# Edge-unit reduction: stacking four tiles' slot sums per PSUM quadrant through a shifted one-hot layout, with matching slot constants and a single window product

A Trainium2 kernel in raw Bass, reviewed for correctness before it was run.

## The reference

~~~python
import numpy as np
import jax
import jax.numpy as jnp
def _softmax(x, axis=-1):
    return jax.nn.softmax(x, axis=axis)
def _gelu(x):
    return jax.nn.gelu(x, approximate=True)
def _silu(x):
    return jax.nn.silu(x)
def _sigmoid(x):
    return jax.nn.sigmoid(x)
def _layernorm(x, axis=-1, eps=1e-05):
    m = jnp.mean(x, axis=axis, keepdims=True)
    v = jnp.var(x, axis=axis, keepdims=True)
    return (x - m) / jnp.sqrt(v + eps)
def _scatter_add(tgt, idx, src, axis=0):
    return tgt.at[idx].add(src)
def _segment_sum(src, seg, n):
    return jax.ops.segment_sum(src, seg, n)
kernel_name = 'mk_gnn_resnorm_d1_gnn_r8_f7e9a5'
def setup_inputs(seed: int=0):
    np.random.seed(seed)
    _w = jnp.asarray
    def _rec_inputs():
        import jax
        import jax.numpy as jnp
        _gk = jax.random.key(seed)
        x = -0.000202 + 1 * jax.random.normal(jax.random.fold_in(_gk, 1), (12500, 64), jnp.float32)
        src = jax.random.randint(jax.random.fold_in(_gk, 2), (400000,), 0, 12500, jnp.int32)
        dst = jax.random.randint(jax.random.fold_in(_gk, 3), (400000,), 0, 12500, jnp.int32)
        _o = jnp.argsort(dst, stable=True)
        src = src[_o]
        dst = dst[_o]
        edge_attr_64 = -8.16379e-05 + 0.999858 * jax.random.normal(jax.random.fold_in(_gk, 12), (400000, 64), jnp.float32)
        edge_weight1 = jax.random.uniform(jax.random.fold_in(_gk, 13), (400000, 1), jnp.float32, 0.0, 0.999999)
        return (x, src, dst, edge_attr_64, edge_weight1)
    x, src, dst, edge_attr_64, edge_weight1 = _rec_inputs()
    def _L0_gnn_setup():
        import jax, jax.numpy as jnp
        import numpy as np
        N_SRC = 12500
        N_DST = 12500
        N_EDGES = 200000
        HID = 64
        key = jax.random.key(seed)
        ks = jax.random.split(key, 7)
        feat_src = jax.random.normal(ks[0], (N_SRC, HID), dtype=jnp.float32)
        review_feat = jax.random.normal(ks[1], (N_EDGES, HID), dtype=jnp.float32)
        edge_w = jax.random.uniform(ks[2], (N_EDGES, 1), dtype=jnp.float32)
        bound = float(np.sqrt(6.0 / (HID + HID)))
        node_w = jax.random.uniform(ks[3], (HID, HID), dtype=jnp.float32, minval=-bound, maxval=bound)
        review_w = jax.random.uniform(ks[4], (HID, HID), dtype=jnp.float32, minval=-bound, maxval=bound)
        src_idx = jax.random.randint(ks[5], (N_EDGES,), 0, N_SRC, dtype=jnp.int32)
        dst_idx = jax.random.randint(ks[6], (N_EDGES,), 0, N_DST, dtype=jnp.int32)
        return {'feat_src': feat_src, 'review_feat': review_feat, 'edge_w': edge_w, 'node_w': node_w, 'review_w': review_w, 'src_idx': src_idx, 'dst_idx': dst_idx}
    _L0_gnn_all = _L0_gnn_setup()
    _L0_gnn_in = {k: v for k, v in _L0_gnn_all.items() if k in ('node_w', 'review_w')}
    del _L0_gnn_all
    return {'x': x, 'src': src, 'dst': dst, 'edge_attr_64': edge_attr_64, 'edge_weight1': edge_weight1, 'L0_gnn_node_w': _L0_gnn_in['node_w'], 'L0_gnn_review_w': _L0_gnn_in['review_w']}
def reference(x, src, dst, edge_attr_64, edge_weight1, L0_gnn_node_w, L0_gnn_review_w):
    import jax
    import jax.numpy as jnp
    def _L0_gnn_ref(feat_src, review_feat, edge_w, node_w, review_w, src_idx, dst_idx):
        import jax, jax.numpy as jnp
        import numpy as np
        N_SRC = 12500
        N_DST = 12500
        N_EDGES = 200000
        HID = 64
        h = feat_src @ node_w.T
        rf = review_feat @ review_w.T
        m = (h[src_idx] + rf) * edge_w
        return jax.ops.segment_sum(m, dst_idx, num_segments=N_DST)
    x = _layernorm(x + _L0_gnn_ref(x, edge_attr_64, edge_weight1, L0_gnn_node_w, L0_gnn_review_w, src, dst), axis=-1)
    return x
_drawn_inputs = setup_inputs
def setup_inputs(seed=0):
    import zlib
    import numpy as np
    out = dict(_drawn_inputs(seed))
    spreads = {}
    factors = {}
    for name, (base, spread) in spreads.items():
        noise = np.random.default_rng([zlib.crc32(name.encode()), seed]).standard_normal(out[name].shape)
        drawn = base * np.exp(spread * noise) if base else spread * noise
        out[name] = jnp.asarray(drawn.astype(out[name].dtype))
    for name, factor in factors.items():
        out[name] = (out[name] * factor).astype(out[name].dtype)
    return out
~~~

## The kernel before

This version passed the check below.

Parts that the change does not touch are left out, as marked.

~~~python
from collections import namedtuple
from contextlib import ExitStack
import concourse.bass as bass
from concourse import mybir
ALU = mybir.AluOpType
ACT = mybir.ActivationFunctionType
F32 = mybir.dt.float32
F16 = mybir.dt.float16
F32R = mybir.dt.float32r
I32 = mybir.dt.int32
U32 = mybir.dt.uint32
AX_X = mybir.AxisListType.X
P = 128
LO_BITS = 7
TILES = 25
CHUNK_SLOTS = 2
PARTS = 5
PART_BUFS = 3
WIN = 128
WIN_SHIFT = 7
GT = 18
HOT_BUFS = 3
W_HIGH = -(1 << 12)
SPAN = 7
UT = 16
SLOTS = 4
BATCH = 4
CYCLE = 16
UNITS = 116
STEPS = (2, 1, 2, 1, 2, 2, 1, 2, 1, 2)
LATE_UNITS = 4
PAD = 32
BEGUN = 2
FAR = -1000.0
LN_EPS = 1e-5
def build(nc, x, src, dst, attr, weight, node_w, review_w, out):
    NODES, F = x.shape
    EDGES = src.shape[0]
    CHUNK = P * TILES
    ALL_CHUNKS = EDGES // CHUNK
    GROUP = GT * P
    UNIT = UT * P
    COUNTED_FROM = UNITS * UNIT
    COUNTED = (EDGES - COUNTED_FROM) // P
    GROUPS = (COUNTED - 1) // GT + 1
    GT0 = COUNTED - (GROUPS - 1) * GT
    PER_PART = TILES // PARTS
    NS = GT * SPAN
    HI = (NODES - 1) // P + 1
    HALF = HI * SPAN // 2
    EVEN = HALF + HALF % 2
    KEYS = HALF + EVEN
    ROUND_GROUPS = len(STEPS)
    ROUNDS = (GROUPS - 1) // ROUND_GROUPS - 1
    BT = BATCH * UT
    BATCHES = UNITS // BATCH
    QUADS = P // PAD
    BLOCKS_U = UT // QUADS
    assert EDGES == ALL_CHUNKS * CHUNK and 2 * F == P
    assert sum(STEPS) == CYCLE and CYCLE == 4 * BATCH and SLOTS == BATCH and UNITS % BATCH == 0
    assert GROUPS - 1 == (ROUNDS + 1) * ROUND_GROUPS and UNITS == (ROUNDS + 1) * CYCLE + LATE_UNITS
    assert GT0 >= HOT_BUFS and GT % HOT_BUFS == 0 and UNITS <= P and GROUPS <= P
    assert TILES == PARTS * PER_PART and WIN == 1 << WIN_SHIFT and P == 1 << LO_BITS
    assert HI % 2 == 0 and EVEN <= 512 and HI * SPAN <= 2048 and NS <= P and ALL_CHUNKS <= P
    MAX_WINDOWS = (NODES - 1) // WIN + 1
    ALL_WINDOWS = MAX_WINDOWS * ALL_CHUNKS
    late_rows = range(((UNITS - LATE_UNITS) * UNIT * NODES // EDGES - WIN) // P,
                      (UNITS * UNIT * NODES // EDGES + 2 * WIN) // P + 1)
    LATE_NODES = (late_rows[0] * P, (late_rows[-1] + 1) * P)
    J = 8
# ... lines 71 to 73 left out
    BLOCKS = len(blocks)
    late = [b for b, (h, _) in enumerate(blocks) if h in late_rows]
    early = [b for b in range(BLOCKS) if b not in late]
    ACT_BLOCKS = len(early) // 2 + 1
    assert late_rows[-1] + 1 < NODES // P and late_rows[0] > 0
    BY_P = NODES // P
    G_DST_DMAS = 1 + (GT - 1) // GT0 + 1
    with ExitStack() as ctx:
        def sb(name, shape, dt=F32):
            return ctx.enter_context(nc.sbuf_tensor(name, shape, dt))
        def ps(name, shape, dt=F32):
            return ctx.enter_context(nc.psum_tensor(name, shape, dt))
        def sem(name):
            return ctx.enter_context(nc.semaphore(name))
        sums = sb("sums", [P, NODES + WIN])
        rows = sb("rows", [P, SLOTS, UT, 2 * F])
        stage = [sb(f"stage{b}", [BT, 2, P], I32) for b in range(2)]
        stage_w = [sb(f"stage_w{b}", [BT, P]) for b in range(2)]
        unit_src = sb("unit_src", [BT, P])
        unit_rel = sb("unit_rel", [BT, P])
        unit_first = sb("unit_first", [BT, 1])
        first_at = sb("first_at", [BT, 2, BATCH * BLOCKS_U])
        first_mask = sb("first_mask", [BT, 2, BATCH * BLOCKS_U])
        quad_of = sb("quad_of", [BT, P])
        all_ones = sb("all_ones", [BT, P])
        part_i = sb("part_i", [P, 2], I32)
        part_f = sb("part_f", [P, 3])
        src_cols = sb("src_cols", [P, BATCH, BT], I32)
        rel_cols = sb("rel_cols", [P, BATCH, 2, BT])
        slot_dst = sb("slot_dst", [P, BATCH, BATCH * BLOCKS_U])
        unit_hot = [sb(f"unit_hot{b}", [P, UT, PAD]) for b in range(2)]
        slot_hot = [sb(f"slot_hot{b}", [P, BLOCKS_U, WIN]) for b in range(2)]
        unit_slots = [sb(f"unit_slots{b}", [P, BLOCKS_U * 2 * F]) for b in range(2)]
        x_tab = sb("x_tab", [P, HI, F])
        counts = sb("counts", [P, HI, NS])
        g_idx = sb("g_idx", [GT, 2, P], I32)
        g_w = sb("g_w", [GT, P])
        g_attr = sb("g_attr", [P, GT, F])
        hi_lo = sb("hi_lo", [GT, 2, P], I32)
        tile_first = sb("tile_first", [GT, 1])
        KEY, LO, REL, W_LOW, W_TOP, W0 = range(6)
        packed = sb("packed", [GT, W0, P])
        cols = sb("cols", [P, W0 + 1, GT])
        slot_rel = sb("slot_rel", [NS, 1])
        slot_no = sb("slot_no", [NS, 1])
        spread = sb("spread", [GT, NS])
        hot_key = [sb(f"hot_key{b}", [P, KEYS], F32R) for b in range(HOT_BUFS)]
        hot_lo = [sb(f"hot_lo{b}", [P, 2, P], F32R) for b in range(HOT_BUFS)]
        hot_rel = sb("hot_rel", [P, GT, SPAN])
        x_sums = sb("x_sums", [P, NS])
        attr_sums = sb("attr_sums", [P, NS])
        fold = sb("fold", [P, F])
        slot_rows = sb("slot_rows", [NS, 2 * F])
        slot_scatter = sb("slot_scatter", [NS, WIN])
        column = sb("column", [P, WIN])
        count16 = sb("count16", [P, KEYS], F16)
        ident = sb("ident", [P, P])
# ... lines 131 to 134 left out
        room = counts[:, :, :].rearrange("p h n -> p (h n)")
        def part(at, np_, shape, dt=F32):
            size = 1
            for n in shape:
                size *= n
            flat = room[0:np_, at:at + size]
# ... lines 141 to 147 left out
        at, u_lo_hi = part(at, UNITS, [2, UT])
        at, u_wide = part(at, UNITS, [2, UT])
        at, u_bad = part(at, UNITS, [1, 8])
        at, u_last = part(at, UNITS, [1, 1])
# ... lines 152 to 155 left out
        at, calm = part(at, 1, [4, LATE_UNITS])
        assert at <= HI * NS
        chunk_rows = rows[:, :, :, :].rearrange("p s t f -> p (s t f)")[:, 0:CHUNK_SLOTS * TILES * 2 * F].rearrange(
            "p (s t f) -> p s t f", s=CHUNK_SLOTS, t=TILES)
        at, dst_i = part(0, ALL_CHUNKS, [1, CHUNK], I32)
# ... lines 161 to 170 left out
        at, dst_sb = part(at, P, [CHUNK_SLOTS, TILES], I32)
        at, w_sb = part(at, P, [CHUNK_SLOTS, TILES])
        at, dst_left = part(at, P, [1, TILES])
        at, scatter = part(at, P, [PART_BUFS, PER_PART * WIN])
        assert at <= HI * NS
        w_both = sb("w_both", [F, 2 * F])
        w_t = sb("w_t", [2 * F, 2 * F])
        w_mean = sb("w_mean", [2 * F, 1])
        x_total = sb("x_total", [P, HI])
        size = 2 * J * F
        square = room[:, 0:size].rearrange("p (b j f) -> p b j f", b=2, j=J)
        var, std, rstd = (room[:, size + n * HI:size + (n + 1) * HI] for n in range(3))
        unit_ps = ps("unit_ps", [P, BLOCKS_U * 2 * F])
        count_ps = [ps(f"count_ps{b}", [P, 2, 512]) for b in range(2)]
        x_sums_ps = ps("x_sums_ps", [P, 512])
        attr_ps = ps("attr_ps", [P, 512])
        turn_ps = ps("turn_ps", [P, 512])
        table_ps, row_ps, w_t_ps = count_ps[0][:, 0, :], count_ps[0][:, 1, :], count_ps[1][:, 1, :]
        out_ps = [count_ps[b][:, :, :].rearrange("p a (j f) -> p (a j) f", f=2 * F) for b in range(2)]
        slot_rows_ps = x_sums_ps[0:NS, P:P + 2 * F]
        slot_window_ps = turn_ps[:, 256:256 + WIN]
        unit_window_ps = turn_ps[:, 384:384 + WIN]
        batch_ps = attr_ps[:, P:P + 3 * BT]
        first_ps = attr_ps[:, P + 3 * BT:P + 3 * BT + BATCH * BLOCKS_U]
        window_ps = unit_ps
        REL_COL = (W0 + 1) * GT
        g_dst_loaded = sem("g_dst_loaded")
        u_dst_loaded = sem("u_dst_loaded")
        w_loaded = sem("w_loaded")
        x_tab_loaded = sem("x_tab_loaded")
        pool_made = sem("pool_made")
        masks_made = sem("masks_made")
        consts_ready = sem("consts_ready")
        dve_step = sem("dve_step")
        col_ready = sem("col_ready")
        rows_turned = sem("rows_turned")
        tables_ready = sem("tables_ready")
# ... lines 208 to 217 left out
        gathered = [sem(f"gathered{s}") for s in range(SLOTS)]
        unit_hot_made = sem("unit_hot_made")
        slot_hot_made = sem("slot_hot_made")
        unit_summed = sem("unit_summed")
        unit_copied = sem("unit_copied")
        unit_multiplied = sem("unit_multiplied")
        added = sem("added")
# ... lines 225 to 317 left out
        def _(sp):
# ... lines 319 to 349 left out
            for c in range(2):
                load_batch(batch_at(0, c))
            sp.dma_start(u_dst, dst[0:COUNTED_FROM].rearrange("(u t e) -> u t e", t=UT, e=P)).then_inc(u_dst_loaded, 16)
            sp.dma_start(g_dst[1:GROUPS, :, :], dst[COUNTED_FROM + GT0 * P:EDGES].rearrange(
                "(g t e) -> g t e", t=GT, e=P)).then_inc(g_dst_loaded, 16)
# ... lines 355 to 371 left out
            with sp.Else():
                for s in range(SLOTS):
                    sp.wait_ge(attr_landed[s], 16)
                    sp.wait_ge(gathered[s], 16 * UT)
                sp.dma_start(dst_i[:, 0, :], dst.rearrange("(c e) -> c e", e=CHUNK)).then_inc(chunk_dst_loaded, 16)
                each_chunk(sp, load_chunk)
# ... lines 378 to 391 left out
        def _(pool):
            def gather_unit(unit):
                s, c = unit.i % SLOTS, unit.i // BATCH
                pool.wait_ge(src_ready, unit.b + 1)
                if not isinstance(unit.u, int) or unit.u >= SLOTS:
                    pool.wait_ge(unit_summed, unit.u - SLOTS + 1 + BEGUN)
                pool.sem_inc(gathers_begun, 1)
                for t in range(UT):
                    k = unit.i % BATCH * UT + t
                    pool.indirect_dma_start(
                        out=rows[:, s, t, 0:F], out_offset=None, in_=x,
                        in_offset=bass.IndirectOffsetOnAxis(ap=src_cols[:, c, k:k + 1].bitcast(U32), axis=0),
                    ).then_inc(gathered[s], 16)
            def gather_chunk(c, s, r):
                pool.wait_ge(src_landed[s], (r + 1) * 16)
                pool.wait_ge(slot_free[s], r + 1)
                pool.sem_inc(gathers_begun, 1)
                for k in range(TILES):
                    pool.indirect_dma_start(
                        out=chunk_rows[:, s, k, 0:F], out_offset=None, in_=x,
                        in_offset=bass.IndirectOffsetOnAxis(ap=src_sb[:, s, k:k + 1].bitcast(U32), axis=0),
                    ).then_inc(chunk_gathered[s][k // PER_PART], 16)
            pool.memset(ident[:, :], 0.0).then_inc(masks_made, 1)
            pool.memset(first_mask[:, 0, :], 1.0).then_inc(masks_made, 1)
            pool.memset(first_mask[:, 1, :], 0.0).then_inc(masks_made, 1)
            pool.iota(quad_of[:, :], pattern=[[1, QUADS], [0, PAD]], base=0, channel_multiplier=0,
                      allow_small_or_imprecise_dtypes=True).then_inc(masks_made, 1)
            pool.iota(part_i[:, 0:1], pattern=[[0, 1]], base=0, channel_multiplier=1).then_inc(masks_made, 1)
            pool.iota(column[:, :], pattern=[[1, WIN]], base=0, channel_multiplier=0,
                      allow_small_or_imprecise_dtypes=True).then_inc(masks_made, 1)
            pool.wait_ge(masks_made, 6)
            pool.affine_select(out=ident[:, :], in_=ident[:, :], compare_op=ALU.not_equal, fill=1.0,
                               base=0, pattern=[[-1, P]], channel_multiplier=1).then_inc(masks_made, 1)
            pool.affine_select(out=first_mask[:, 0, :], in_=first_mask[:, 0, :], compare_op=ALU.is_ge, fill=0.0,
                               base=0, pattern=[[-QUADS, BATCH * BLOCKS_U]], channel_multiplier=1
                               ).then_inc(masks_made, 1)
            pool.affine_select(out=first_mask[:, 1, :].rearrange("p (u b) -> p u b", u=BATCH),
                               in_=first_mask[:, 1, :].rearrange("p (u b) -> p u b", u=BATCH),
                               compare_op=ALU.not_equal, fill=-1.0,
                               base=0, pattern=[[-UT, BATCH], [0, BLOCKS_U]], channel_multiplier=1
                               ).then_inc(masks_made, 1)
            pool.wait_ge(masks_made, 9)
            pool.affine_select(out=first_mask[:, 0, :], in_=first_mask[:, 0, :], compare_op=ALU.is_ge, fill=0.0,
                               base=QUADS - 1, pattern=[[QUADS, BATCH * BLOCKS_U]], channel_multiplier=-1
                               ).then_inc(masks_made, 1)
            pool.memset(spread[:, :], 1.0).then_inc(pool_made, 1)
            pool.memset(fold[:, :], 0.0).then_inc(pool_made, 1)
            pool.iota(count16[:, :], pattern=[[1, KEYS]], base=0, channel_multiplier=0,
                      allow_small_or_imprecise_dtypes=True).then_inc(pool_made, 1)
            pool.iota(slot_far[:, 0, :], pattern=[[-SPAN, GT]], base=0, channel_multiplier=1,
                      allow_small_or_imprecise_dtypes=True).then_inc(pool_made, 1)
            pool.wait_ge(pool_made, 4)
            pool.affine_select(out=fold[:, :], in_=fold[:, :], compare_op=ALU.not_equal, fill=1.0,
                               base=0, pattern=[[-1, F]], channel_multiplier=1).then_inc(pool_made, 1)
            pool.affine_select(out=spread[:, :], in_=spread[:, :], compare_op=ALU.is_ge, fill=0.0,
                               base=0, pattern=[[1, NS]], channel_multiplier=-SPAN).then_inc(pool_made, 1)
            pool.wait_ge(pool_made, 6)
            pool.affine_select(out=fold[:, :], in_=fold[:, :], compare_op=ALU.not_equal, fill=1.0,
                               base=-F, pattern=[[-1, F]], channel_multiplier=1).then_inc(pool_made, 1)
            pool.affine_select(out=spread[:, :], in_=spread[:, :], compare_op=ALU.is_ge, fill=0.0,
                               base=SPAN - 1, pattern=[[-1, NS]], channel_multiplier=SPAN).then_inc(pool_made, 1)
            for i in range(SLOTS):
                gather_unit(unit_at(0, i))
# ... lines 455 to 463 left out
            with pool.Else():
                for s in range(SLOTS):
                    pool.wait_ge(attr_landed[s], 16)
                    pool.wait_ge(gathered[s], 16 * UT)
                each_chunk(pool, gather_chunk)
            for n, b in enumerate((early + late)[ACT_BLOCKS:]):
                h0, j = blocks[b]
                y = x_tab[:, h0:h0 + j, :]
                pool.wait_ge(rstd_ready, ACT_BLOCKS + n + 1)
                pool.tensor_tensor(y, y, rstd[:, h0:h0 + j].unsqueeze(2).to_broadcast([P, j, F]), ALU.mult
                                   ).then_inc(pool_scaled, 1)
        @block.vector
        def _(dve):
            steps = 0
            def step(ins):
                nonlocal steps
                steps += 1
                ins.then_inc(dve_step, 1)
                dve.wait_ge(dve_step, steps)
            def prepare_batch(batch):
# ... lines 484 to 488 left out
                dve.tensor_copy(unit_src[:, :], src_i)
                dve.wait_ge(batch_step, batch.q + 1)
                dve.tensor_scalar(unit_rel[:, :], dst_i, unit_first[:, 0:1], None, ALU.subtract)
                dve.tensor_scalar(first_at[:, :, :], first_mask[:, :, :], unit_first[:, 0:1], None, ALU.mult
                                  ).then_inc(batch_prepared, 1)
            def take_src(batch):
                dve.wait_ge(batch_read, batch.q + 1)
                dve.tensor_copy(src_cols[:, batch.buf, :], batch_ps[:, 0:BT]).then_inc(src_ready, 1)
            def make_unit_hot(unit):
                h, k = unit.i % 2, unit.i % BATCH * UT
                dve.wait_ge(batch_read, unit.b + 1)
                dve.wait_ge(unit_summed, unit.u - 1 + BEGUN)
                hot = unit_hot[h][:, :, 0:SPAN]
                rel, w = (rel_cols[:, unit.i // BATCH, n, k:k + UT].unsqueeze(2).to_broadcast([P, UT, SPAN])
                          for n in range(2))
                dve.tensor_tensor(hot, column[:, 0:SPAN].unsqueeze(1).to_broadcast([P, UT, SPAN]), rel, ALU.is_equal
                                  ).then_inc(unit_hot_made, 1)
                dve.wait_ge(unit_hot_made, unit.u * 2 + 1)
                dve.tensor_tensor(hot, hot, w, ALU.mult).then_inc(unit_hot_made, 1)
            def make_slot_hot(unit):
                k = unit.i % BATCH * BLOCKS_U
                dve.wait_ge(batch_read, unit.b + 1)
                dve.wait_ge(unit_multiplied, unit.u - 1 + BEGUN)
                dve.tensor_tensor(slot_hot[unit.i % 2][:, :, :],
                                  column[:, :].unsqueeze(1).to_broadcast([P, BLOCKS_U, WIN]),
                                  slot_dst[:, unit.i // BATCH, k:k + BLOCKS_U].unsqueeze(2).to_broadcast(
                                      [P, BLOCKS_U, WIN]), ALU.is_equal).then_inc(slot_hot_made, 1)
            def copy_unit(unit):
                dve.wait_ge(unit_summed, unit.u + 1 + BEGUN)
                dve.tensor_copy(unit_slots[unit.i % 2][:, :], unit_ps[:, :]).then_inc(unit_copied, 1)
            def add_unit(unit, before):
                base = dve.value_load(unit_tab[0:1, bass.ds(unit.u, 1)], min_val=0, max_val=NODES - 1)
                dve.wait_ge(added, before)
                dve.wait_ge(unit_multiplied, unit.u + 1 + BEGUN)
                dve.tensor_tensor(sums[:, bass.ds(base, WIN)], sums[:, bass.ds(base, WIN)], unit_window_ps, ALU.add
                                  ).then_inc(added, 1)
            def add_chunk(c, s, r, first=None):
                base = dve.value_load(base_tab[0:1, 0, bass.ds(c, 1)], min_val=0, max_val=NODES - 1)
                if first is None:
                    first = dve.value_load(window_tab[0:1, 0, bass.ds(c, 1)], min_val=0, max_val=ALL_WINDOWS)
                until = dve.value_load(window_tab[0:1, 0, bass.ds(c + 1, 1)], min_val=0, max_val=ALL_WINDOWS)
                dve.wait_ge(edge_landed[s], (r + 1) * 48)
# ... lines 531 to 533 left out
                with dve.Fori(first, until) as w:
                    dve.wait_ge(left_ready, w + c + 2)
                    for q in range(PARTS):
                        if q >= PART_BUFS:
                            dve.wait_ge(part_used[q - PART_BUFS], w + 1)
                        for i in range(PER_PART):
                            k = q * PER_PART + i
                            made = dve.tensor_scalar(scatter[:, q % PART_BUFS, i * WIN:(i + 1) * WIN], column[:, :],
                                                     dst_left[:, 0, k:k + 1], w_sb[:, s, k:k + 1],
                                                     ALU.is_equal, ALU.mult)
                        made.then_inc(scatter_ready[q], 1)
                    dve.wait_ge(window_summed, w + 1)
                    dve.wait_ge(window_added, w + 1)
                    dve.tensor_scalar(dst_left[:, 0, :], dst_left[:, 0, :], float(WIN), None, ALU.subtract
                                      ).then_inc(left_ready, 1)
                    to = nc.s_assert_within(
                        base + (w - first) * WIN, 0, NODES - 1, skip_runtime_bounds_check_because=
                        "a chunk's last window begins at or before its largest dst, which is a node")
                    dve.tensor_tensor(sums[:, bass.ds(to, WIN)], sums[:, bass.ds(to, WIN)],
                                      window_ps[:, 0:WIN], ALU.add).then_inc(window_added, 1)
                dve.sem_inc(slot_free[s], 1)
                return until
# ... lines 556 to 637 left out
            def centre(b):
                h0, j = blocks[b]
                y = x_tab[:, h0:h0 + j, :]
                dve.scalar_tensor_tensor(y, x_total[:, h0:h0 + j].unsqueeze(2).to_broadcast([P, j, F]), -1.0 / F, y,
                                         ALU.mult, ALU.add).then_inc(centred, 1)
            def finish(which, before):
# ... lines 644 to 654 left out
                        h0, j = blocks[which[n - 1]]
                        dve.wait_ge(squared, before + n)
                        dve.tensor_reduce(var[:, h0:h0 + j], square[:, (before + n - 1) % 2, 0:j, :], AX_X, ALU.add
                                          ).then_inc(var_ready, 1)
                    if n >= 2:
                        h0, j = blocks[which[n - 2]]
                        dve.wait_ge(std_ready, before + n - 1)
                        dve.reciprocal(rstd[:, h0:h0 + j], std[:, h0:h0 + j]).then_inc(rstd_ready, 1)
            def sums_are_ready(adds):
                dve.wait_ge(added, adds)
                dve.sem_inc(sums_ready, 1)
            dve.wait_ge(masks_made, 6)
            step(dve.tensor_scalar(part_i[:, 1:2], part_i[:, 0:1], QUADS - 1, None, ALU.bitwise_and))
            step(dve.tensor_copy(part_f[:, 0:1], part_i[:, 1:2]))
            dve.tensor_scalar(quad_of[:, :], quad_of[:, :], part_f[0:BT, 0:1], None, ALU.is_equal)
            dve.memset(all_ones[:, :], 1.0)
            step(dve.tensor_scalar(part_i[:, 1:2], part_i[:, 0:1], PAD - 1, None, ALU.bitwise_and))
            step(dve.tensor_copy(part_f[:, 1:2], part_i[:, 1:2]))
            step(dve.tensor_scalar(part_f[:, 2:3], part_f[:, 1:2], float(SPAN), FAR, ALU.is_ge, ALU.mult))
            step(dve.tensor_tensor(part_f[:, 1:2], part_f[:, 1:2], part_f[:, 2:3], ALU.add))
            dve.wait_ge(masks_made, 10)
            prepare_batch(batch_at(0, 0))
            for h in range(2):
                dve.memset(unit_hot[h][:, :, :], 0.0)
            dve.memset(eps[:, :], LN_EPS)
            dve.memset(x_sums[:, :], 0.0)
            dve.memset(attr_sums[:, :], 0.0)
            dve.memset(slot_rel[:, :], -1.0)
            dve.memset(x_tab[:, HI - 1, :], 0.0).then_inc(consts_ready, 1)
            take_src(batch_at(0, 0))
            prepare_batch(batch_at(0, 1))
            dve.wait_ge(pool_made, 8)
            step(dve.tensor_scalar(slot_far[:, 1, :], slot_far[:, 0, :], 0.0, float(P), ALU.is_lt, ALU.mult))
            step(dve.scalar_tensor_tensor(slot_far[:, 1, :], slot_far[:, 1, :], float(P), slot_far[:, 0, :],
                                          ALU.mult, ALU.add))
            dve.tensor_reduce(slot_no[:, :], slot_far[:, 1, :], AX_X, ALU.min)
# ... lines 691 to 693 left out
            dve.tensor_reduce(u_lo_hi[:, 0, :], u_dst, AX_X, ALU.min)
            step(dve.tensor_reduce(u_lo_hi[:, 1, :], u_dst, AX_X, ALU.max))
            dve.wait_ge(g_dst_loaded, G_DST_DMAS * 16)
            dve.tensor_reduce(g_lo_hi[:, 0, :], g_dst, AX_X, ALU.min)
            step(dve.tensor_reduce(g_lo_hi[:, 1, :], g_dst, AX_X, ALU.max))
            for lo_hi, wide in ((u_lo_hi, u_wide), (g_lo_hi, g_wide)):
                dve.tensor_tensor(wide[:, 0, :], lo_hi[:, 1, :], lo_hi[:, 0, :], ALU.subtract)
                made = dve.tensor_scalar(wide[:, 1, :], lo_hi[:, 0, :], lo_hi[:, 0, 0:1], None, ALU.subtract)
            dve.tensor_reduce(u_last[:, 0, :], u_lo_hi[:, 1, :], AX_X, ALU.max)
            step(made)
            for wide, bad in ((u_wide, u_bad), (g_wide, g_bad)):
                dve.tensor_reduce(bad[:, 0, 0:1], wide[:, 0, :], AX_X, ALU.max)
# ... lines 706 to 733 left out
            step(dve.tensor_reduce(g_worst[:, 0, 0:1], bad_row[:, 0, :], AX_X, ALU.max))
            dve.tensor_scalar(flag_tab[:, 0:1], g_worst[:, 0, 0:1], 0.0, None, ALU.is_equal).then_inc(tables_ready, 1)
            dve.wait_ge(w_turned, 1)
            step(dve.tensor_reduce(w_mean[:, :], w_t_ps[:, 0:F], AX_X, ALU.add))
# ... lines 738 to 816 left out
        def _(act):
# ... lines 818 to 820 left out
                    act.dma_start(to, dram[edges_of(g)].rearrange("(t e) -> t e", e=P)).then_inc(g_rows_landed, 16)
            def load_attr(g):
                act.dma_start(g_attr[:, 0:tiles_of(g), :], attr[edges_of(g), :].rearrange("(t e) f -> e t f", e=P)
                              ).then_inc(g_attr_landed, 16)
            def read_batch(batch):
                act.wait_ge(batch_turned, batch.q + 1)
                act.activation(slot_dst[:, batch.buf, :], first_ps, ACT.Identity, bias=part_f[:, 1:2])
                act.activation(rel_cols[:, batch.buf, :, :].rearrange("p n t -> p (n t)"), batch_ps[:, BT:3 * BT],
                               ACT.Copy).then_inc(batch_read, 1)
            def copy_unit(unit):
                act.wait_ge(unit_summed, unit.u + 1 + BEGUN)
                act.wait_ge(unit_multiplied, unit.u - 1 + BEGUN)
                act.activation(unit_slots[unit.i % 2][:, :], unit_ps[:, :], ACT.Copy).then_inc(unit_copied, 1)
            def read_cols(g):
                act.wait_ge(turned, g + 1)
                if not isinstance(g, int) or g >= 1:
                    act.wait_ge(slots_hot, g)
                nt = tiles_of(g)
                act.activation(slot_rel[0:nt * SPAN, :], turn_ps[0:nt * SPAN, REL_COL:REL_COL + 1], ACT.Identity,
                               bias=slot_no[0:nt * SPAN, 0:1])
                act.activation(cols[:, :, 0:nt], turn_ps[:, 0:REL_COL].rearrange("p (q t) -> p q t", t=GT)[:, :, 0:nt],
                               ACT.Copy).then_inc(cols_ready, 1)
            def read_slots(g):
                act.wait_ge(slots_turned, g + 1)
                act.activation(slot_rows[:, :], slot_rows_ps, ACT.Copy).then_inc(slots_read, 1)
            def read_counts(g, tiles):
                n0 = tiles_before(g)
                for t in tiles:
                    act.wait_ge(counted, n0 + t + 1)
                    if t == 0 and not (isinstance(g, int) and g == 0):
                        act.wait_ge(x_summed, g)
                    act.activation(
                        counts[:, :, t * SPAN:(t + 1) * SPAN].rearrange("p (a h) d -> p a h d", a=2),
                        count_ps[t % 2][:, :, 0:HALF].rearrange("p a (h d) -> p a h d", d=SPAN), ACT.Copy
                    ).then_inc(counts_read, 1)
            def read_attr(g):
                for odd in range(2):
                    half = slice(odd * F, (odd + 1) * F)
                    tiles = slice(odd, tiles_of(g), 2)
                    last = act.activation(attr_sums[half, :].rearrange("p (t d) -> p t d", d=SPAN)[:, tiles, :],
                                          attr_ps[half, 0:NS].rearrange("p (t d) -> p t d", d=SPAN)[:, tiles, :],
                                          ACT.Copy)
                last.then_inc(attr_read, 1)
            def read_x_sums(g):
                act.wait_ge(x_summed, g + 1)
                ns = tiles_of(g) * SPAN
                act.activation(x_sums[:, 0:ns], x_sums_ps[:, 0:ns], ACT.Copy).then_inc(x_read, 1)
            act.sem_inc(unit_copied, BEGUN)
            load_rows(0)
# ... lines 870 to 923 left out
            for n in range(ACT_BLOCKS):
                h0, j = blocks[early[n]]
                act.wait_ge(rstd_ready, n + 1)
                for h in range(h0, h0 + j):
                    last = act.activation(x_tab[:, h, :], x_tab[:, h, :], ACT.Copy, scale=rstd[:, h:h + 1])
                last.then_inc(act_scaled, 1)
            for n in range(len(early), BLOCKS):
                square_and_root(n)
        @block.tensor
        def _(pe):
            def turn_batch(batch):
                pe.wait_ge(batch_prepared, batch.q + 1)
                if not isinstance(batch.q, int) or batch.q >= 1:
                    pe.wait_ge(batch_read, batch.q)
                    pe.wait_ge(src_ready, batch.q)
                pe.matmul(first_ps, quad_of[:, :], first_at[:, 0, :], start=True, stop=False)
                pe.matmul(first_ps, all_ones[:, :], first_at[:, 1, :], start=False, stop=True)
                for n, from_ in enumerate((unit_src, unit_rel, stage_w[batch.stage])):
                    done = pe.transpose(batch_ps[:, n * BT:(n + 1) * BT], from_[:, :], ident[0:BT, 0:BT])
                done.then_inc(batch_turned, 1)
            def sum_unit(unit):
                s, h = unit.i % SLOTS, unit.i % 2
                pe.wait_ge(unit_hot_made, unit.u * 2 + 2)
                pe.wait_ge(attr_landed[s], (unit.b + 1) * 16)
                pe.wait_ge(gathered[s], (unit.b + 1) * (16 * UT))
                pe.wait_ge(unit_copied, unit.u + BEGUN)
                for b in range(BLOCKS_U):
                    for j in range(QUADS):
                        t = b * QUADS + j
                        done = pe.matmul(unit_ps[j * PAD:(j + 1) * PAD, b * 2 * F:(b + 1) * 2 * F],
                                         unit_hot[h][:, t, :], rows[:, s, t, :], start=True, stop=True)
                done.then_inc(unit_summed, 1)
            def multiply_unit(unit, before):
                pe.wait_ge(unit_copied, unit.u + 1 + BEGUN)
                pe.wait_ge(slot_hot_made, unit.u + 1)
                pe.wait_ge(added, before)
                for b in range(BLOCKS_U):
                    done = pe.matmul(unit_window_ps, unit_slots[unit.i % 2][:, b * 2 * F:(b + 1) * 2 * F],
                                     slot_hot[unit.i % 2][:, b, :], start=(b == 0), stop=(b == BLOCKS_U - 1))
                done.then_inc(unit_multiplied, 1)
            def sum_chunk(c, s, r, first=None):
                if first is None:
                    first = pe.value_load(window_tab[0:1, 0, bass.ds(c, 1)], min_val=0, max_val=ALL_WINDOWS)
                until = pe.value_load(window_tab[0:1, 0, bass.ds(c + 1, 1)], min_val=0, max_val=ALL_WINDOWS)
                with pe.Fori(first, until) as w:
                    pe.wait_ge(edge_landed[s], (r + 1) * 48)
                    pe.wait_ge(window_added, w + 1)
                    for k in range(TILES):
                        if k % PER_PART == 0:
                            pe.wait_ge(scatter_ready[k // PER_PART], w + 1)
                            pe.wait_ge(chunk_gathered[s][k // PER_PART], (r + 1) * (16 * PER_PART))
                        q, i = divmod(k, PER_PART)
                        done = pe.matmul(window_ps[:, 0:WIN], chunk_rows[:, s, k, :],
                                         scatter[:, q % PART_BUFS, i * WIN:(i + 1) * WIN],
                                         start=(k == 0), stop=(k == TILES - 1))
                        if i == PER_PART - 1 and q < PARTS - PART_BUFS:
                            done.then_inc(part_used[q], 1)
                    done.then_inc(window_summed, 1)
                return until
            def turn_cols(g):
# ... lines 984 to 986 left out
                nt = tiles_of(g)
                pe.matmul(turn_ps[0:nt * SPAN, REL_COL:REL_COL + 1], spread[0:nt, 0:nt * SPAN], tile_first[0:nt, 0:1],
                          start=True, stop=True)
                for q in range(W0):
                    pe.transpose(turn_ps[:, q * GT:q * GT + nt], packed[0:nt, q, :], ident[0:nt, 0:nt])
# ... lines 992 to 1013 left out
            def sum_x(g, batch=None):
# ... lines 1015 to 1018 left out
                for hi in range(HI):
# ... lines 1020 to 1026 left out
                    done = pe.matmul(x_sums_ps[half * F:(half + 1) * F, 0:ns], x_tab[:, hi, :], counts[:, hi, 0:ns],
                                     start=(hi < 2), stop=(hi >= HI - 2))
                done.then_inc(x_summed, 1)
            def turn_slots(g):
                pe.wait_ge(x_read, g + 1)
# ... lines 1032 to 1110 left out
            with pe.Else():
# ... lines 1112 to 1117 left out
                pe.matmul(table_ps[:, 0:ALL_CHUNKS], ones[0:ALL_CHUNKS, 0, :], lo_diag[:, 0, :],
                          start=True, stop=True).then_inc(chunk_turned, 1)
                pe.wait_ge(chunk_tables, 1)
                each_chunk(pe, sum_chunk)
                multiply_out(early, 0, 2)
            multiply_out(late, len(early), 2)
INPUTS = ["x", "src", "dst", "edge_attr_64", "edge_weight1", "L0_gnn_node_w", "L0_gnn_review_w"]
def kernel(**inputs):
# ... lines 1126 to 1130 left out
    for name in INPUTS:
        a = np.ascontiguousarray(inputs[name])
        arrays[name] = a
        args.append(nc.dram_tensor(name, a.shape, mybir.dt.from_np(a.dtype), kind="ExternalInput").ap())
    out = nc.dram_tensor("out", arrays["x"].shape, F32, kind="ExternalOutput").ap()
# ... lines 1136 to 1139 left out
~~~

## The change

Each unit of 16 tiles used to leave 7 useful rows in every 32-row quadrant, spread over four 128-column blocks of a PSUM bank. The new layout gives each tile an 8-row strip and accumulates four tiles into one quadrant, so a whole unit fits in one `[128, 128]` block. A row pitch of `QUADS * PAD + SUB` in `unit_hot` makes each 32-column weight window place its one-hot columns at offset `8 * q`. The copy out of PSUM, the slot one-hot and the product into the window then each shrink to a quarter.

~~~diff
--- before.py
+++ after.py
@@ -29,8 +29,9 @@
 UNITS = 116
 STEPS = (2, 1, 2, 1, 2, 2, 1, 2, 1, 2)
 LATE_UNITS = 4
 PAD = 32
+SUB = 8
 BEGUN = 2
 FAR = -1000.0
 LN_EPS = 1e-5
 def build(nc, x, src, dst, attr, weight, node_w, review_w, out):
@@ -54,9 +55,10 @@
     ROUNDS = (GROUPS - 1) // ROUND_GROUPS - 1
     BT = BATCH * UT
     BATCHES = UNITS // BATCH
     QUADS = P // PAD
-    BLOCKS_U = UT // QUADS
+    STACK = UT // QUADS
+    assert STACK * SUB == PAD and SPAN <= SUB
     assert EDGES == ALL_CHUNKS * CHUNK and 2 * F == P
     assert sum(STEPS) == CYCLE and CYCLE == 4 * BATCH and SLOTS == BATCH and UNITS % BATCH == 0
     assert GROUPS - 1 == (ROUNDS + 1) * ROUND_GROUPS and UNITS == (ROUNDS + 1) * CYCLE + LATE_UNITS
     assert GT0 >= HOT_BUFS and GT % HOT_BUFS == 0 and UNITS <= P and GROUPS <= P
@@ -91,20 +93,20 @@
         stage_w = [sb(f"stage_w{b}", [BT, P]) for b in range(2)]
         unit_src = sb("unit_src", [BT, P])
         unit_rel = sb("unit_rel", [BT, P])
         unit_first = sb("unit_first", [BT, 1])
-        first_at = sb("first_at", [BT, 2, BATCH * BLOCKS_U])
-        first_mask = sb("first_mask", [BT, 2, BATCH * BLOCKS_U])
+        first_at = sb("first_at", [BT, 2, BATCH])
+        first_mask = sb("first_mask", [BT, 2, BATCH])
         quad_of = sb("quad_of", [BT, P])
         all_ones = sb("all_ones", [BT, P])
         part_i = sb("part_i", [P, 2], I32)
         part_f = sb("part_f", [P, 3])
         src_cols = sb("src_cols", [P, BATCH, BT], I32)
         rel_cols = sb("rel_cols", [P, BATCH, 2, BT])
-        slot_dst = sb("slot_dst", [P, BATCH, BATCH * BLOCKS_U])
-        unit_hot = [sb(f"unit_hot{b}", [P, UT, PAD]) for b in range(2)]
-        slot_hot = [sb(f"slot_hot{b}", [P, BLOCKS_U, WIN]) for b in range(2)]
-        unit_slots = [sb(f"unit_slots{b}", [P, BLOCKS_U * 2 * F]) for b in range(2)]
+        slot_dst = sb("slot_dst", [P, BATCH, BATCH])
+        unit_hot = [sb(f"unit_hot{b}", [P, STACK, QUADS * PAD + SUB]) for b in range(2)]
+        slot_hot = [sb(f"slot_hot{b}", [P, WIN]) for b in range(2)]
+        unit_slots = [sb(f"unit_slots{b}", [P, 2 * F]) for b in range(2)]
         x_tab = sb("x_tab", [P, HI, F])
         counts = sb("counts", [P, HI, NS])
         g_idx = sb("g_idx", [GT, 2, P], I32)
         g_w = sb("g_w", [GT, P])
@@ -179,9 +181,9 @@
         x_total = sb("x_total", [P, HI])
         size = 2 * J * F
         square = room[:, 0:size].rearrange("p (b j f) -> p b j f", b=2, j=J)
         var, std, rstd = (room[:, size + n * HI:size + (n + 1) * HI] for n in range(3))
-        unit_ps = ps("unit_ps", [P, BLOCKS_U * 2 * F])
+        unit_ps = ps("unit_ps", [P, 512])
         count_ps = [ps(f"count_ps{b}", [P, 2, 512]) for b in range(2)]
         x_sums_ps = ps("x_sums_ps", [P, 512])
         attr_ps = ps("attr_ps", [P, 512])
         turn_ps = ps("turn_ps", [P, 512])
@@ -190,10 +192,10 @@
         slot_rows_ps = x_sums_ps[0:NS, P:P + 2 * F]
         slot_window_ps = turn_ps[:, 256:256 + WIN]
         unit_window_ps = turn_ps[:, 384:384 + WIN]
         batch_ps = attr_ps[:, P:P + 3 * BT]
-        first_ps = attr_ps[:, P + 3 * BT:P + 3 * BT + BATCH * BLOCKS_U]
-        window_ps = unit_ps
+        first_ps = attr_ps[:, P + 3 * BT:P + 3 * BT + BATCH]
+        window_ps = unit_ps[:, 0:WIN]
         REL_COL = (W0 + 1) * GT
         g_dst_loaded = sem("g_dst_loaded")
         u_dst_loaded = sem("u_dst_loaded")
         w_loaded = sem("w_loaded")
@@ -413,27 +415,26 @@
                     ).then_inc(chunk_gathered[s][k // PER_PART], 16)
             pool.memset(ident[:, :], 0.0).then_inc(masks_made, 1)
             pool.memset(first_mask[:, 0, :], 1.0).then_inc(masks_made, 1)
             pool.memset(first_mask[:, 1, :], 0.0).then_inc(masks_made, 1)
-            pool.iota(quad_of[:, :], pattern=[[1, QUADS], [0, PAD]], base=0, channel_multiplier=0,
+            pool.iota(quad_of[:, :], pattern=[[1, QUADS], [QUADS, STACK], [0, SUB]], base=0, channel_multiplier=0,
                       allow_small_or_imprecise_dtypes=True).then_inc(masks_made, 1)
             pool.iota(part_i[:, 0:1], pattern=[[0, 1]], base=0, channel_multiplier=1).then_inc(masks_made, 1)
             pool.iota(column[:, :], pattern=[[1, WIN]], base=0, channel_multiplier=0,
                       allow_small_or_imprecise_dtypes=True).then_inc(masks_made, 1)
             pool.wait_ge(masks_made, 6)
             pool.affine_select(out=ident[:, :], in_=ident[:, :], compare_op=ALU.not_equal, fill=1.0,
                                base=0, pattern=[[-1, P]], channel_multiplier=1).then_inc(masks_made, 1)
             pool.affine_select(out=first_mask[:, 0, :], in_=first_mask[:, 0, :], compare_op=ALU.is_ge, fill=0.0,
-                               base=0, pattern=[[-QUADS, BATCH * BLOCKS_U]], channel_multiplier=1
+                               base=0, pattern=[[-UT, BATCH]], channel_multiplier=1
                                ).then_inc(masks_made, 1)
-            pool.affine_select(out=first_mask[:, 1, :].rearrange("p (u b) -> p u b", u=BATCH),
-                               in_=first_mask[:, 1, :].rearrange("p (u b) -> p u b", u=BATCH),
+            pool.affine_select(out=first_mask[:, 1, :], in_=first_mask[:, 1, :],
                                compare_op=ALU.not_equal, fill=-1.0,
-                               base=0, pattern=[[-UT, BATCH], [0, BLOCKS_U]], channel_multiplier=1
+                               base=0, pattern=[[-UT, BATCH]], channel_multiplier=1
                                ).then_inc(masks_made, 1)
             pool.wait_ge(masks_made, 9)
             pool.affine_select(out=first_mask[:, 0, :], in_=first_mask[:, 0, :], compare_op=ALU.is_ge, fill=0.0,
-                               base=QUADS - 1, pattern=[[QUADS, BATCH * BLOCKS_U]], channel_multiplier=-1
+                               base=UT - 1, pattern=[[UT, BATCH]], channel_multiplier=-1
                                ).then_inc(masks_made, 1)
             pool.memset(spread[:, :], 1.0).then_inc(pool_made, 1)
             pool.memset(fold[:, :], 0.0).then_inc(pool_made, 1)
             pool.iota(count16[:, :], pattern=[[1, KEYS]], base=0, channel_multiplier=0,
@@ -497,26 +498,25 @@
             def make_unit_hot(unit):
                 h, k = unit.i % 2, unit.i % BATCH * UT
                 dve.wait_ge(batch_read, unit.b + 1)
                 dve.wait_ge(unit_summed, unit.u - 1 + BEGUN)
-                hot = unit_hot[h][:, :, 0:SPAN]
-                rel, w = (rel_cols[:, unit.i // BATCH, n, k:k + UT].unsqueeze(2).to_broadcast([P, UT, SPAN])
-                          for n in range(2))
-                dve.tensor_tensor(hot, column[:, 0:SPAN].unsqueeze(1).to_broadcast([P, UT, SPAN]), rel, ALU.is_equal
-                                  ).then_inc(unit_hot_made, 1)
+                hot = unit_hot[h][:, :, 0:QUADS * PAD].rearrange("p q (j c) -> p q j c", j=QUADS)[:, :, :, 0:SPAN]
+                shape = [P, STACK, QUADS, SPAN]
+                rel, w = (rel_cols[:, unit.i // BATCH, n, k:k + UT].rearrange("p (q j) -> p q j", q=STACK)
+                          .unsqueeze(3).to_broadcast(shape) for n in range(2))
+                number = column[:, 0:SPAN].unsqueeze(1).unsqueeze(1).to_broadcast(shape)
+                dve.tensor_tensor(hot, number, rel, ALU.is_equal).then_inc(unit_hot_made, 1)
                 dve.wait_ge(unit_hot_made, unit.u * 2 + 1)
                 dve.tensor_tensor(hot, hot, w, ALU.mult).then_inc(unit_hot_made, 1)
             def make_slot_hot(unit):
-                k = unit.i % BATCH * BLOCKS_U
+                k = unit.i % BATCH
                 dve.wait_ge(batch_read, unit.b + 1)
                 dve.wait_ge(unit_multiplied, unit.u - 1 + BEGUN)
-                dve.tensor_tensor(slot_hot[unit.i % 2][:, :, :],
-                                  column[:, :].unsqueeze(1).to_broadcast([P, BLOCKS_U, WIN]),
-                                  slot_dst[:, unit.i // BATCH, k:k + BLOCKS_U].unsqueeze(2).to_broadcast(
-                                      [P, BLOCKS_U, WIN]), ALU.is_equal).then_inc(slot_hot_made, 1)
+                dve.tensor_scalar(slot_hot[unit.i % 2][:, :], column[:, :], slot_dst[:, unit.i // BATCH, k:k + 1],
+                                  None, ALU.is_equal).then_inc(slot_hot_made, 1)
             def copy_unit(unit):
                 dve.wait_ge(unit_summed, unit.u + 1 + BEGUN)
-                dve.tensor_copy(unit_slots[unit.i % 2][:, :], unit_ps[:, :]).then_inc(unit_copied, 1)
+                dve.tensor_copy(unit_slots[unit.i % 2][:, :], unit_ps[:, 0:2 * F]).then_inc(unit_copied, 1)
             def add_unit(unit, before):
                 base = dve.value_load(unit_tab[0:1, bass.ds(unit.u, 1)], min_val=0, max_val=NODES - 1)
                 dve.wait_ge(added, before)
                 dve.wait_ge(unit_multiplied, unit.u + 1 + BEGUN)
@@ -663,13 +663,13 @@
             def sums_are_ready(adds):
                 dve.wait_ge(added, adds)
                 dve.sem_inc(sums_ready, 1)
             dve.wait_ge(masks_made, 6)
-            step(dve.tensor_scalar(part_i[:, 1:2], part_i[:, 0:1], QUADS - 1, None, ALU.bitwise_and))
+            step(dve.tensor_scalar(part_i[:, 1:2], part_i[:, 0:1], UT - 1, None, ALU.bitwise_and))
             step(dve.tensor_copy(part_f[:, 0:1], part_i[:, 1:2]))
             dve.tensor_scalar(quad_of[:, :], quad_of[:, :], part_f[0:BT, 0:1], None, ALU.is_equal)
             dve.memset(all_ones[:, :], 1.0)
-            step(dve.tensor_scalar(part_i[:, 1:2], part_i[:, 0:1], PAD - 1, None, ALU.bitwise_and))
+            step(dve.tensor_scalar(part_i[:, 1:2], part_i[:, 0:1], SUB - 1, None, ALU.bitwise_and))
             step(dve.tensor_copy(part_f[:, 1:2], part_i[:, 1:2]))
             step(dve.tensor_scalar(part_f[:, 2:3], part_f[:, 1:2], float(SPAN), FAR, ALU.is_ge, ALU.mult))
             step(dve.tensor_tensor(part_f[:, 1:2], part_f[:, 1:2], part_f[:, 2:3], ALU.add))
             dve.wait_ge(masks_made, 10)
@@ -829,9 +829,9 @@
                                ACT.Copy).then_inc(batch_read, 1)
             def copy_unit(unit):
                 act.wait_ge(unit_summed, unit.u + 1 + BEGUN)
                 act.wait_ge(unit_multiplied, unit.u - 1 + BEGUN)
-                act.activation(unit_slots[unit.i % 2][:, :], unit_ps[:, :], ACT.Copy).then_inc(unit_copied, 1)
+                act.activation(unit_slots[unit.i % 2][:, :], unit_ps[:, 0:2 * F], ACT.Copy).then_inc(unit_copied, 1)
             def read_cols(g):
                 act.wait_ge(turned, g + 1)
                 if not isinstance(g, int) or g >= 1:
                     act.wait_ge(slots_hot, g)
@@ -946,21 +946,21 @@
                 pe.wait_ge(unit_hot_made, unit.u * 2 + 2)
                 pe.wait_ge(attr_landed[s], (unit.b + 1) * 16)
                 pe.wait_ge(gathered[s], (unit.b + 1) * (16 * UT))
                 pe.wait_ge(unit_copied, unit.u + BEGUN)
-                for b in range(BLOCKS_U):
+                hot = unit_hot[h][:, :, :].rearrange("p q c -> p (q c)")
+                for q in range(STACK):
                     for j in range(QUADS):
-                        t = b * QUADS + j
-                        done = pe.matmul(unit_ps[j * PAD:(j + 1) * PAD, b * 2 * F:(b + 1) * 2 * F],
-                                         unit_hot[h][:, t, :], rows[:, s, t, :], start=True, stop=True)
+                        at = (q * QUADS + j) * PAD
+                        done = pe.matmul(unit_ps[j * PAD:(j + 1) * PAD, 0:2 * F], hot[:, at:at + PAD],
+                                         rows[:, s, q * QUADS + j, :], start=(q == 0), stop=(q == STACK - 1))
                 done.then_inc(unit_summed, 1)
             def multiply_unit(unit, before):
                 pe.wait_ge(unit_copied, unit.u + 1 + BEGUN)
                 pe.wait_ge(slot_hot_made, unit.u + 1)
                 pe.wait_ge(added, before)
-                for b in range(BLOCKS_U):
-                    done = pe.matmul(unit_window_ps, unit_slots[unit.i % 2][:, b * 2 * F:(b + 1) * 2 * F],
-                                     slot_hot[unit.i % 2][:, b, :], start=(b == 0), stop=(b == BLOCKS_U - 1))
+                done = pe.matmul(unit_window_ps, unit_slots[unit.i % 2][:, :], slot_hot[unit.i % 2][:, :],
+                                 start=True, stop=True)
                 done.then_inc(unit_multiplied, 1)
             def sum_chunk(c, s, r, first=None):
                 if first is None:
                     first = pe.value_load(window_tab[0:1, 0, bass.ds(c, 1)], min_val=0, max_val=ALL_WINDOWS)
~~~

## The check

The check is the build for the chip, then a run in the instruction-level simulator with its race detector on. The run must end, and the outputs must be finite and agree with the reference within bounds. The ways it can end:

A. it passes
B. a data race: two accesses to the same memory (SBUF, PSUM or DRAM) that nothing orders, a PSUM bank conflict among them
C. a semaphore race: a wait that different increments can meet, or an increment or clear that is not ordered with a wait and can change what the wait sees
D. deadlock or hang: instructions wait on each other for ever, whether the build finds the cycle, the simulator stops, or the run times out
E. NaN or inf turns up in an output or on the way
F. wrong values: finite, but they differ from the reference by more than the check allows
G. a read of memory that was never written or still holds another tile's data, or an access out of bounds
H. the build refuses the kernel: no space, an operand or instruction that the hardware rules do not allow, or a check of the builder such as low-precision accumulation
I. the chip stops the program with an error

## The review, before the run

**One-hot layout (`unit_hot`).** DVE writes tile (q, j) at flat column `q*136 + j*32 + 0..6`. PE reads the window `at = (q*4 + j)*32`, which is `q*128 + j*32`.
- The ones therefore sit at offset `8q..8q+6` in the window. The largest offset is 30, below 32, so no window contains another tile's columns.
- The last read ends at 512 of 544 columns, and the highest write is 510.
- `dve.memset(unit_hot[h][:, :, :], 0.0)` covers everything, and every unit writes the same positions, so the gaps stay zero and no read is uninitialised.

**PSUM accumulation (`unit_ps`).** This place deserves the least trust. Four groups, one per quadrant, are open at once in one bank, with `start=(q == 0)` issued for j = 0..3 before any continuation.
- The Trainium skill's PSUM page says a starting matmul clears the written-bits of its bank only on the quadrants it writes. Each output here is exactly one aligned 32-partition quadrant, so the groups are independent.
- `sum_x` already interleaves two halves of `x_sums_ps` with `start=(hi < 2)`, and that version passed.
- Output starts at 0/32/64/96 were used before.
- Each q adds exact zeros to the other strips. All 128 partitions of columns 0:128 are written before the copy.

**Slot mapping.** Partition `p = 32j + 8q + r` must name tile `4q + j`.
- The iota `[[1, QUADS], [QUADS, STACK], [0, SUB]]` yields `j + 4q`, and it has 4*4*8 = 128 elements.
- It is compared with `part & 15`, which is the tile number within the unit for `k = 16u + t`.
- `first_mask[:, 0, :]` keeps `0 <= k - 16u <= 15`; `first_mask[:, 1, :]` is -1 at `k = 16u`.
- `first_ps[p, u]` is therefore `first[16u + t] - first[16u]`, as required.
- The bias is `p & 7`, plus `FAR` at r = 7, which can match no column. The sums in that row are zero anyway.

**Shapes.** `slot_dst` is `[P, 4 buffers, 4 units]`; it is written from the 4-column `first_ps` and indexed by `unit.i // BATCH` and `unit.i % BATCH`. `first_ps` takes columns 320..323 of `attr_ps`. `unit_slots` and `slot_hot` are both `[128, 128]`, which gives `[features, window]` as before. `window_ps` is now a slice, and its visible users take `window_ps[:, 0:WIN]`.

**Instruction forms.** `make_unit_hot` now uses a partition dimension and three free dimensions in `tensor_tensor`. The skill describes three 3-D patterns for that layout, with partitions carried separately, so it fits. The output steps 136/32/1 cannot merge but need no fourth dimension. All operands start at partition 0.

**Ordering.** No wait or increment changes.
- `unit_hot` reuse is held by `unit_summed >= u - 1 + BEGUN`.
- PE waits for `unit_hot_made >= 2u + 2`.
- `unit_ps` reuse is held by `unit_copied >= u + BEGUN`.
- `slot_hot` reuse waits for `unit_multiplied >= u - 1 + BEGUN`.
- The multiply waits for `added` before it overwrites `unit_window_ps`. It is now a single start/stop matmul, so no group stays open in the `turn_ps` bank.
- `sum_unit` and `multiply_unit` each still increment once, on their last matmul.
- `masks_made` still counts 6, 9 and 10.

**Space.** `unit_hot` grows by 128 bytes per buffer per partition. `slot_hot` and `unit_slots` each shrink by 1536 bytes per buffer. `unit_ps` still fills one bank.

**Numerics.** Slot indices are small integers, exact in fp32. Feature sums gain only zero additions.

**Left open.** The omitted lines could still name `BLOCKS_U` or use the old `part_f` values. Every visible use was converted, and no visible line uses `part_f` for another purpose.

Chances: A 88%, B 2%, C 1%, D 1%, E 1%, F 3%, G 1%, H 3%, I 0%.

Forecast: A

## The result

The version passed the check.

## An earlier try

An earlier version of this change failed with a data race:

~~~text
PsumBankConflict: PSUM bank conflict (core 0): DVE READ(unit_ps) and the earlier PE WRITE(unit_ps) both use PSUM bank 0, partitions 0-31, and nothing orders them: the earlier instruction is PE instruction #15555 and engine DVE is only synchronized with PE instructions through #15542. Two engines may not access one 2048-byte PSUM bank within the same 32-partition quadrant at the same time, reads included and whether or not their bytes overlap (here partitions 0-31 on PE and 0-127 on DVE): the bank is one single-ported RAM per partition and the hardware does not arbitrate. On trn2 the NEFF runs to completion and NRT reports TRAINIUM_NC_ERROR_TYPE_PSUM_COLLISION (NRT_EXEC_COMPLETED_WITH_ERR, code 1004), a colliding read can return corrupted data and a colliding Activation or DVE write is mostly dropped; measured for every pairing of a PE write, an Activation read or write and a DVE read or write in one block, clean across quadrants and across banks. Order the two with a semaphore wait, or put them on different banks. (neuron-cc's scheduler fences such pairs, in a pass concourse does not run; Tile serializes the accesses to each PSUM bank.)
[cut]
~~~

From that version to this one:

~~~diff
--- before.py
+++ after.py
@@ -176,31 +176,31 @@
         at, scatter = part(at, P, [PART_BUFS, PER_PART * WIN])
         assert at <= HI * NS
         w_both = sb("w_both", [F, 2 * F])
         w_t = sb("w_t", [2 * F, 2 * F])
         w_mean = sb("w_mean", [2 * F, 1])
         x_total = sb("x_total", [P, HI])
         size = 2 * J * F
         square = room[:, 0:size].rearrange("p (b j f) -> p b j f", b=2, j=J)
         var, std, rstd = (room[:, size + n * HI:size + (n + 1) * HI] for n in range(3))
-        unit_ps = ps("unit_ps", [P, 4, 2 * F])
+        unit_ps = ps("unit_ps", [P, 512])
         count_ps = [ps(f"count_ps{b}", [P, 2, 512]) for b in range(2)]
         x_sums_ps = ps("x_sums_ps", [P, 512])
         attr_ps = ps("attr_ps", [P, 512])
         turn_ps = ps("turn_ps", [P, 512])
         table_ps, row_ps, w_t_ps = count_ps[0][:, 0, :], count_ps[0][:, 1, :], count_ps[1][:, 1, :]
         out_ps = [count_ps[b][:, :, :].rearrange("p a (j f) -> p (a j) f", f=2 * F) for b in range(2)]
         slot_rows_ps = x_sums_ps[0:NS, P:P + 2 * F]
         slot_window_ps = turn_ps[:, 256:256 + WIN]
         unit_window_ps = turn_ps[:, 384:384 + WIN]
         batch_ps = attr_ps[:, P:P + 3 * BT]
         first_ps = attr_ps[:, P + 3 * BT:P + 3 * BT + BATCH]
-        window_ps = unit_ps[:, 0, :]
+        window_ps = unit_ps[:, 0:WIN]
         REL_COL = (W0 + 1) * GT
         g_dst_loaded = sem("g_dst_loaded")
         u_dst_loaded = sem("u_dst_loaded")
         w_loaded = sem("w_loaded")
         x_tab_loaded = sem("x_tab_loaded")
         pool_made = sem("pool_made")
         masks_made = sem("masks_made")
         consts_ready = sem("consts_ready")
         dve_step = sem("dve_step")
@@ -509,19 +509,19 @@
                 dve.tensor_tensor(hot, hot, w, ALU.mult).then_inc(unit_hot_made, 1)
             def make_slot_hot(unit):
                 k = unit.i % BATCH
                 dve.wait_ge(batch_read, unit.b + 1)
                 dve.wait_ge(unit_multiplied, unit.u - 1 + BEGUN)
                 dve.tensor_scalar(slot_hot[unit.i % 2][:, :], column[:, :], slot_dst[:, unit.i // BATCH, k:k + 1],
                                   None, ALU.is_equal).then_inc(slot_hot_made, 1)
             def copy_unit(unit):
                 dve.wait_ge(unit_summed, unit.u + 1 + BEGUN)
-                dve.tensor_copy(unit_slots[unit.i % 2][:, :], unit_ps[:, unit.i % 2, :]).then_inc(unit_copied, 1)
+                dve.tensor_copy(unit_slots[unit.i % 2][:, :], unit_ps[:, 0:2 * F]).then_inc(unit_copied, 1)
             def add_unit(unit, before):
                 base = dve.value_load(unit_tab[0:1, bass.ds(unit.u, 1)], min_val=0, max_val=NODES - 1)
                 dve.wait_ge(added, before)
                 dve.wait_ge(unit_multiplied, unit.u + 1 + BEGUN)
                 dve.tensor_tensor(sums[:, bass.ds(base, WIN)], sums[:, bass.ds(base, WIN)], unit_window_ps, ALU.add
                                   ).then_inc(added, 1)
             def add_chunk(c, s, r, first=None):
                 base = dve.value_load(base_tab[0:1, 0, bass.ds(c, 1)], min_val=0, max_val=NODES - 1)
                 if first is None:
@@ -824,19 +824,19 @@
                               ).then_inc(g_attr_landed, 16)
             def read_batch(batch):
                 act.wait_ge(batch_turned, batch.q + 1)
                 act.activation(slot_dst[:, batch.buf, :], first_ps, ACT.Identity, bias=part_f[:, 1:2])
                 act.activation(rel_cols[:, batch.buf, :, :].rearrange("p n t -> p (n t)"), batch_ps[:, BT:3 * BT],
                                ACT.Copy).then_inc(batch_read, 1)
             def copy_unit(unit):
                 act.wait_ge(unit_summed, unit.u + 1 + BEGUN)
                 act.wait_ge(unit_multiplied, unit.u - 1 + BEGUN)
-                act.activation(unit_slots[unit.i % 2][:, :], unit_ps[:, unit.i % 2, :], ACT.Copy).then_inc(unit_copied, 1)
+                act.activation(unit_slots[unit.i % 2][:, :], unit_ps[:, 0:2 * F], ACT.Copy).then_inc(unit_copied, 1)
             def read_cols(g):
                 act.wait_ge(turned, g + 1)
                 if not isinstance(g, int) or g >= 1:
                     act.wait_ge(slots_hot, g)
                 nt = tiles_of(g)
                 act.activation(slot_rel[0:nt * SPAN, :], turn_ps[0:nt * SPAN, REL_COL:REL_COL + 1], ACT.Identity,
                                bias=slot_no[0:nt * SPAN, 0:1])
                 act.activation(cols[:, :, 0:nt], turn_ps[:, 0:REL_COL].rearrange("p (q t) -> p q t", t=GT)[:, :, 0:nt],
                                ACT.Copy).then_inc(cols_ready, 1)
@@ -940,24 +940,24 @@
                 pe.matmul(first_ps, all_ones[:, :], first_at[:, 1, :], start=False, stop=True)
                 for n, from_ in enumerate((unit_src, unit_rel, stage_w[batch.stage])):
                     done = pe.transpose(batch_ps[:, n * BT:(n + 1) * BT], from_[:, :], ident[0:BT, 0:BT])
                 done.then_inc(batch_turned, 1)
             def sum_unit(unit):
                 s, h = unit.i % SLOTS, unit.i % 2
                 pe.wait_ge(unit_hot_made, unit.u * 2 + 2)
                 pe.wait_ge(attr_landed[s], (unit.b + 1) * 16)
                 pe.wait_ge(gathered[s], (unit.b + 1) * (16 * UT))
-                pe.wait_ge(unit_copied, unit.u - 1 + BEGUN)
+                pe.wait_ge(unit_copied, unit.u + BEGUN)
                 hot = unit_hot[h][:, :, :].rearrange("p q c -> p (q c)")
                 for q in range(STACK):
                     for j in range(QUADS):
                         at = (q * QUADS + j) * PAD
-                        done = pe.matmul(unit_ps[j * PAD:(j + 1) * PAD, h, :], hot[:, at:at + PAD],
+                        done = pe.matmul(unit_ps[j * PAD:(j + 1) * PAD, 0:2 * F], hot[:, at:at + PAD],
                                          rows[:, s, q * QUADS + j, :], start=(q == 0), stop=(q == STACK - 1))
                 done.then_inc(unit_summed, 1)
             def multiply_unit(unit, before):
                 pe.wait_ge(unit_copied, unit.u + 1 + BEGUN)
                 pe.wait_ge(slot_hot_made, unit.u + 1)
                 pe.wait_ge(added, before)
                 done = pe.matmul(unit_window_ps, unit_slots[unit.i % 2][:, :], slot_hot[unit.i % 2][:, :],
                                  start=True, stop=True)
                 done.then_inc(unit_multiplied, 1)
~~~

## Why

**The copy out of `unit_ps` against the next unit's sums.** The earlier try decides this place. It split `unit_ps` as `[P, 4, 2 * F]`, let units alternate between slices `unit.i % 2`, and made PE wait only for `unit_copied, unit.u - 1 + BEGUN`. With fp32, 4 × 128 columns are 2048 bytes, so both slices lay in one bank.

PE could therefore write one slice while DVE still read the other. The tool reported such a pair, without naming the slices: `DVE READ(unit_ps)` against `PE WRITE(unit_ps)`, bank 0, "whether or not their bytes overlap".

This version uses columns `0:2 * F` for every unit and waits with `pe.wait_ge(unit_copied, unit.u + BEGUN)`. `act.sem_inc(unit_copied, BEGUN)` gives the starting 2, and each copy adds 1. For unit 5 the wait is 7, which means the copies of units 0 to 4 are done.

In the other direction, each copy waits for `unit_summed, unit.u + 1 + BEGUN`. Sum and copy thus alternate strictly. The two engines that have a `copy_unit`, DVE and Activation, also never have copies of two units outstanding together. A threshold one lower was the slip that broke the earlier try.

**Four accumulation groups in one bank.** The q loop is outermost, so the four j groups are open together. The Trainium skill's PSUM page gives the clearing region as the bank times the 32-partition quadrants written. `unit_ps[j * PAD:(j + 1) * PAD, 0:2 * F]` is one such quadrant per group, so no start clears another group's bits.

Within a quadrant only `start=(q == 0)` clears. Keeping the old `start=True, stop=True` would have let each q overwrite all 32 rows, leaving only the strip of q = 3.

**The shifted one-hot.** Tile (q, j) is written at column `136q + 32j`, and its window begins at `128q + 32j`, so the ones fall at offset `8q`. The farthest is 24 + 6 = 30, inside 32. Without the `+ SUB` in the row pitch, all four tiles would land at offset 0 and their sums would mix.

The gaps come from `dve.memset(unit_hot[h][:, :, :], 0.0)` and no visible line writes them again. Windows read up to column 512 of 544.

**Slot constants.** Row `32j + 8q + r` belongs to tile `4q + j`. The pattern `[[1, QUADS], [QUADS, STACK], [0, SUB]]` produces that number, `UT - 1` masks the partition to the tile in its unit, and `SUB - 1` gives r. Left at `PAD - 1`, the second mask would give every row of the strips with q ≥ 1 the `FAR` bias and drop their sums. Left at `QUADS - 1`, the first would match no tile in those strips and give them a wrong offset. Either answer would be finite and wrong. Strip row 7 gets `FAR` and matches no window column.

**The window product.** `multiply_unit` is one matmul with `start=True, stop=True`. It still waits for the copy, for `slot_hot` and for `added` before it overwrites `unit_window_ps`.

**What the evidence does not settle.** The passing run covers the version as a whole; no run removes one part of it. Only the `unit_copied` wait and the slice layout have a failing counterpart; the other slips above are reasoning, not run. The branches behind `sp.Else()`, `pool.Else()` and `pe.Else()`, the last of which uses the narrowed `window_ps` through `sum_chunk`, depend on the data, and no output shows whether the run entered them. Nothing here measures speed.

## On a chip

The skill's PSUM page reports per-quadrant clearing and bank collisions as measured on trn2, so the accumulation and the fence around the copy rest on measured behaviour. No chip run of this kernel is shown, so its results and timing there, on data that takes the `Else` branches or not, stay open.

## The review in hindsight

The forecast was right. Two steps carry it: the finding that each group owns exactly one aligned quadrant, and the line "`unit_ps` reuse is held by `unit_copied >= u + BEGUN`".

The weakness is one of emphasis. The review gave its least trust to the four open groups and gave the `unit_ps` fence one line with no count. The earlier try shows that this fence was where the same redesign broke.

Shrinking a unit to 128 columns leaves three quarters of the bank idle, which invites a ping-pong inside it. That made it worth saying why the full wait is still needed. Counting the initial `BEGUN` plus one increment per copy would have shown that the threshold means all earlier copies are done. The review did note that `unit_ps` still fills one bank; joining that to the fence would have shown that no column slice of `unit_ps` could relax it.

The layout arithmetic (pitch 136, largest offset 30, iota order, masks) was worked out with numbers. The unseen lines were marked as open rather than assumed.

## What to carry to other kernels

When a change shrinks what a PSUM tile holds, the freed columns of the same bank are not a second buffer. A PE write and a DVE or Activation access in one bank and quadrant must be ordered even when their bytes are disjoint, so count the reuse wait against the bank and not the slice. For groups interleaved in one bank on trn2 that each begin with their own `start=True` matmul, check that each owns whole 32-partition quadrants and that only its first matmul starts the group. When a one-hot layout is permuted, recompute the address of every strip and the constants that name it.
